# A change to a kernel

A Trainium2 kernel in raw Bass. Each change is traced through the code before it is run; then its result is given, and at the end why.

## The inputs

From the reference program:

~~~python
kernel_name = 'mk_perceiver_d1_seqx_r8_0be8db'
~~~

The reference program's inputs, by name, type and shape:

~~~text
x: float32 [1, 64, 512]
ctx_4096: float32 [1, 6272, 512]
L0_xattn_Wq: float32 [512, 4096]
L0_xattn_bq: float32 [4096]
L0_xattn_Wkv: float32 [512, 2048]
L0_xattn_bkv: float32 [2048]
L0_xattn_Wo: float32 [4096, 512]
L0_xattn_bo: float32 [512]
L0_attn_codes_attn: int32 [4, 512, 512]
L0_attn_scales_attn: float32 [4, 512, 8]
L0_attn_codes_gu: int32 [2, 1792, 512]
L0_attn_scales_gu: float32 [2, 1792, 8]
L0_attn_codes_down: int32 [512, 1792]
L0_attn_scales_down: float32 [512, 28]
L0_attn_lora_A_h: float32 [6, 16, 512]
L0_attn_lora_A_down: float32 [16, 1792]
L0_attn_lora_B_attn: float32 [4, 512, 16]
L0_attn_lora_B_gu: float32 [2, 1792, 16]
L0_attn_lora_B_down: float32 [512, 16]
L0_ffn_W_base: float32 [512, 512]
L0_ffn_b_base: float32 [512]
L0_ffn_enc0: float32 [32, 512]
L0_ffn_enc1: float32 [8, 512]
L0_ffn_coefs0: float32 [3, 512, 32]
L0_ffn_coefs1: float32 [3, 512, 8]
L0_ffn_mask0: bool [3, 512, 32]
L0_ffn_mask1: bool [3, 512, 8]
~~~

## The kernel

This version passes the check below. Parts that the changes do not touch are left out, as marked.

~~~python
from contextlib import ExitStack
import numpy as np
import concourse.bass as bass
from concourse import mybir
ALU = mybir.AluOpType
ACT = mybir.ActivationFunctionType
AX_X = mybir.AxisListType.X
F32 = mybir.dt.float32
F32R = mybir.dt.float32r
I32 = mybir.dt.int32
U16 = mybir.dt.uint16
U8 = mybir.dt.uint8
BF16 = mybir.dt.bfloat16
P = 128
HID = 512
KT = HID // P
TOK = 64
KEYS = 6272
D = 128
NKV = 8
G = 4
NH = NKV * G
ROWS = G * TOK
RT = ROWS // P
CT = 7
CHUNK = CT * P
NCH = KEYS // CHUNK
HALF = CHUNK // 2
SCALE = float(1.0 / np.sqrt(D))
FFN = 1792
FT = FFN // P
RANK = 16
R0, R1, NEXP = 32, 8, 3
RR = R0 + R1
QBLK = 64
NF4 = [-1.0, -0.6961928009986877, -0.5250730514526367, -0.39491748809814453, -0.28444138169288635,
       -0.18477343022823334, -0.09105003625154495, 0.0, 0.07958029955625534, 0.16093020141124725,
       0.24611230194568634, 0.33791524171829224, 0.44070982933044434, 0.5626170039176941,
       0.7229568362236023, 1.0]
TW = 512
def lines_above():
    return [(NF4[p + 1] - NF4[p], NF4[p] - (NF4[p + 1] - NF4[p]) * p) for p in (8, 10, 12, 14)]
def lines_below():
    slopes = [NF4[p] - NF4[p + 1] for p in (0, 2, 4)] + [(NF4[5] - NF4[7]) / 2.0]
    return [(a, -NF4[p] - a * p) for a, p in zip(slopes, (0, 2, 4, 6))]
LINES = lines_above() + lines_below()
ATT_TILES = 4 * KT
GU_COLS = 2 * FFN // TW
GU_TILES = KT * GU_COLS
NT = ATT_TILES + GU_TILES + FT
EXTRA = NT - NCH * NKV
PIECE = CHUNK // 4
PIECES = KT * (CHUNK // PIECE)
PAIR_PIECES = (5, 5, 5, 1)
EPS = 1e-5
HIGHEST = 3.0e38
def split_matmuls(nc, out, hi, lo, rhi, rlo, start=True, stop=True):
    nc.tensor.matmul(out, hi, rhi, start=start, stop=False)
    nc.tensor.matmul(out, hi, rlo, start=False, stop=False)
    return nc.tensor.matmul(out, lo, rhi, start=False, stop=stop)
def wait_apart(eng, sem, value, passed):
    eng.wait_ge(sem, value)
    eng.sem_inc(passed, 1)
def perceiver_block(nc, x, ctx_t, wq, bq, wkv, bk, bv, wo, bo, codes, scales, lora_a, lora_a_down, lora_b,
                    lora_b_down, w_base, b_base, enc, coefs, mask, fourier, ident_in, out):
    with ExitStack() as top:
        def sem(name):
            return top.enter_context(nc.semaphore(name))
        where = {}
        def sb(stack, name, shape, dt):
            handle = stack.enter_context(nc.sbuf_tensor(name, shape, dt))
            where[name] = nc.sbuf_base - 4 * int(np.prod(shape[1:]))
            return handle
        def psum(stack, name, shape):
            return stack.enter_context(nc.psum_tensor(name, shape, F32))
        weights = nc.dram_tensor("expanded_weights", [NT - EXTRA, P, TW], F32).ap()
        four_dram = nc.dram_tensor("folded_fourier", [RR, HID], F32).ap()
        ident = sb(top, "ident", [P, P], F32)
# ... lines 79 to 87 left out
        bk_sb = sb(phase1, "bk_sb", [P, NKV], F32)
        even_hi = sb(phase1, "ctx_even_hi", [P, KT, CHUNK], F32R)
        even_lo = sb(phase1, "ctx_even_lo", [P, KT, CHUNK], F32R)
        prologue(nc, ctx_t, x, wq, bq, wkv, bk, bv, coefs, mask, fourier, ident_in, ident, acc, denom, mins,
                 bv_sb, bk_sb, four_dram, wkv_hi, wkv_lo, q_hi, q_lo, even_hi, even_lo, sem, sb, psum)
        attention_and_tail(nc, ctx_t, codes, scales, weights, wo, bo, lora_a, lora_a_down, lora_b, lora_b_down, w_base,
                           b_base, enc, out, x, four_dram, ident, acc, denom, mins, bk_sb, bv_sb, wkv_hi, wkv_lo,
                           q_hi, q_lo, even_hi, even_lo, where, sem, sb, psum)
        phase1.close()
def prologue(nc, ctx_t, x, wq, bq, wkv, bk, bv, coefs, mask, fourier, ident_in, ident, acc, denom, mins, bv_sb,
             bk_sb, four_dram, wkv_hi, wkv_lo, q_hi, q_lo, ctx_hi, ctx_lo, sem, sb, psum):
    STAGES = 3
    WQ_SLOTS = 4
    NG = NH // 8
    CTX_LOADS = KT // 2
    with ExitStack() as st:
        x_sb = sb(st, "x_in_sb", [TOK, HID], F32)
        w_four = sb(st, "w_four_out", [RR, HID], F32)
        xhat = sb(st, "xhat0", [TOK, HID], F32)
        stats = sb(st, "stats0", [TOK, 6], F32)
        mv = sb(st, "mv0", [TOK, 4], F32)
        xt = sb(st, "xt0", [P, KT, TOK], F32)
        bq_sb = sb(st, "bq_sb", [P, NH], F32)
# ... lines 111 to 130 left out
        def staged(n):
            slot = n % STAGES
            if n < KT:
                return wkv[:, n], stage[:, slot], wkv_hi[:, n], wkv_lo[:, n]
            k = 2 * (n - KT)
            place = stage[:, slot, 0:2 * CHUNK].rearrange("p (k c) -> p k c", k=2)
            return ctx_t[0, k:k + 2].rearrange("k p c -> p k c"), place, ctx_hi[:, k:k + 2], ctx_lo[:, k:k + 2]
        LOADS = KT + CTX_LOADS
        block = st.enter_context(nc.Block())
        @block.sync
        def _(sp):
            sp.dma_start(x_sb[:], x).then_inc(x_in, 16)
            sp.dma_start(ident[:], ident_in).then_inc(x_in, 16)
            for g in range(NG * 2):
                if g == 2:
                    for dst, src in ((bq_sb, bq), (bk_sb, bk), (bv_sb, bv)):
                        sp.dma_start(dst[:], src).then_inc(vecs_in, 16)
                if g >= WQ_SLOTS:
                    sp.wait_ge(q_psum, g - WQ_SLOTS + 1)
                sp.dma_start(wq_sb[:, g % WQ_SLOTS], wq[:, :, g * TW:(g + 1) * TW]).then_inc(
                    wq_in[g % WQ_SLOTS], 16)
            sp.wait_ge(folded_out, 1)
            sp.dma_start(four_dram, w_four[:]).then_inc(four_stored, 16)
            sp.wait_ge(four_stored, 16)
        @block.scalar
        def _(act):
            def load(n):
                src, place, _, _ = staged(n)
                act.dma_start(place, src).then_inc(stage_in[n % STAGES], 16)
            load(0)
            act.wait_ge(var_ready, 1)
            nc.scalar.activation(mv[:, 3:4], mv[:, 2:3], ACT.Sqrt).then_inc(std_ready, 1)
            for n in range(1, STAGES):
                load(n)
            for n in range(LOADS):
                _, place, hi, _ = staged(n)
                act.wait_ge(stage_in[n % STAGES], 16 * (n // STAGES + 1))
                nc.scalar.activation(hi, place, ACT.Copy).then_inc(stage_rounded, 1)
                if n >= 1 and n - 1 + STAGES < LOADS:
                    act.wait_ge(stage_split, n)
                    load(n - 1 + STAGES)
        @block.gpsimd
        def _(pool):
            pool.dma_start(co[:], coefs).then_inc(coef_in, 16)
            pool.dma_start(mk[:], mask).then_inc(coef_in, 16)
            pool.dma_start(four[:], fourier).then_inc(four_in, 16)
            pool.wait_ge(coef_in, 32)
            nc.gpsimd.tensor_copy(cm[:], mk[:]).then_inc(masked, 1)
            pool.wait_ge(masked, 1)
            nc.gpsimd.tensor_tensor(cm[:], cm[:], co[:], ALU.mult).then_inc(masked, 1)
            pool.wait_ge(masked, 2)
            nc.gpsimd.tensor_tensor(ws[:], cm[:, :, 0, :], cm[:, :, 1, :], ALU.add).then_inc(masked, 1)
            pool.wait_ge(masked, 3)
            nc.gpsimd.tensor_tensor(ws[:], ws[:], cm[:, :, 2, :], ALU.add).then_inc(summed, 1)
            nc.gpsimd.memset(acc[:], 0.0)
            nc.gpsimd.memset(denom[:], 0.0)
            nc.gpsimd.memset(mins[:], HIGHEST)
        @block.vector
        def _(dve):
            dve.wait_ge(x_in, 32)
            nc.vector.bn_stats(stats[:], x_sb[:]).then_inc(ln_step, 1)
            dve.wait_ge(ln_step, 1)
            nc.vector.bn_aggr(mv[:, 0:2], stats[:]).then_inc(ln_step, 1)
            dve.wait_ge(ln_step, 2)
            nc.vector.tensor_scalar(mv[:, 2:3], mv[:, 1:2], EPS, None, ALU.add).then_inc(var_ready, 1)
            dve.wait_ge(std_ready, 1)
            nc.vector.reciprocal(mv[:, 2:3], mv[:, 3:4]).then_inc(ln_step, 1)
            dve.wait_ge(ln_step, 3)
            nc.vector.tensor_scalar(xhat[:], x_sb[:], mv[:, 0:1], mv[:, 2:3], ALU.subtract,
                                    ALU.mult).then_inc(xhat_ready, 1)
            dve.wait_ge(xt_psum, 1)
            nc.vector.tensor_copy(xt[:], p_x[:]).then_inc(xt_ready, 1)
            dve.wait_ge(vecs_in, 48)
            def split_stage(n):
                _, place, hi, lo = staged(n)
                dve.wait_ge(stage_rounded, n + 1)
                nc.vector.tensor_tensor(lo, place, hi.bitcast(F32), ALU.subtract).then_inc(stage_split, 1)
            def finish_queries(g):
                dve.wait_ge(q_psum, 2 * g + 2)
                heads = q_f[:, g % 2].rearrange("p (h t) -> p h t", h=8)
                nc.vector.tensor_tensor(heads, p_q[:, g % 2].rearrange("p (h t) -> p h t", h=8),
                                        bq_sb[:, 8 * g:8 * g + 8].unsqueeze(2).broadcast_to([P, 8, TOK]),
                                        ALU.add).then_inc(q_biased, 1)
                dve.wait_ge(q_biased, g + 1)
                two = slice(2 * g, 2 * g + 2)
                q3 = q_f[:, g % 2].rearrange("p (h r) -> p h r", h=2)
                nc.vector.tensor_copy(q_hi[:, two], q3).then_inc(q_rounded, 1)
                dve.wait_ge(q_rounded, g + 1)
                nc.vector.tensor_tensor(q_lo[:, two], q3, q_hi[:, two].bitcast(F32), ALU.subtract)
            for n in range(LOADS):
                split_stage(n)
                if n % 2 == 1:
                    finish_queries(n // 2)
                if n == 0:
                    dve.wait_ge(folded, 1)
                    nc.vector.tensor_scalar(w_four[:], p_w[:], 0.5, None, ALU.mult).then_inc(folded_out, 1)
            finish_queries(NG - 1)
        @block.tensor
        def _(pe):
            pe.wait_ge(xhat_ready, 1)
            for k in range(KT):
                t = nc.tensor.transpose(p_x[:, k, :], xhat[:, k * P:(k + 1) * P], ident[0:TOK, 0:TOK])
            t.then_inc(xt_psum, 1)
            pe.wait_ge(xt_ready, 1)
            pe.wait_ge(summed, 1)
            pe.wait_ge(four_in, 16)
            for k in range(KT):
                m = nc.tensor.matmul(p_w[:], ws[:, k, :], four[:, k, :], start=(k == 0), stop=(k == KT - 1))
            m.then_inc(folded, 1)
            for g in range(2 * NG):
                pe.wait_ge(wq_in[g % WQ_SLOTS], 16 * (g // WQ_SLOTS + 1))
                if g >= 4 and g % 2 == 0:
                    pe.wait_ge(q_biased, g // 2 - 1)
                for h in range(4):
                    col = (g % 2) * 4 * TOK + h * TOK
                    for k in range(KT):
                        m = nc.tensor.matmul(p_q[:, (g // 2) % 2, col:col + TOK],
                                             wq_sb[:, g % WQ_SLOTS, k, h * D:(h + 1) * D], xt[:, k, :],
                                             start=(k == 0), stop=(k == KT - 1))
                m.then_inc(q_psum, 1)
def attention_and_tail(nc, ctx_t, codes, scales, weights, wo, bo, lora_a, lora_a_down, lora_b, lora_b_down, w_base,
                       b_base, enc, out, x, four_dram, ident, acc, denom, mins, bk_sb, bv_sb, wkv_hi, wkv_lo,
                       q_hi, q_lo, even_hi, even_lo, where, sem, sb, psum):
    with ExitStack() as st:
        ctx_st = sb(st, "ctx_st", [P, PIECE], F32)
        ctx_hi = [even_hi, sb(st, "ctx_odd_hi", [P, KT, CHUNK], F32R)]
        ctx_lo = [even_lo, sb(st, "ctx_odd_lo", [P, KT, CHUNK], F32R)]
        v_hi = sb(st, "v_hi", [P, CT, 2 * D], F32R)
        v_lo = sb(st, "v_lo", [P, CT, 2 * D], F32R)
        k_hi = sb(st, "k_hi", [P, CHUNK], F32R)
        k_lo = sb(st, "k_lo", [P, CHUNK], F32R)
        probs = sb(st, "probs", [P, RT, CHUNK], F32)
        pt_hi = sb(st, "pt_hi", [P, CT, ROWS], F32R)
        pt_lo = sb(st, "pt_lo", [P, CT, ROWS], F32R)
        o_t = sb(st, "o_t", [P, ROWS], F32)
        small = sb(st, "drop_and_offsets", [P, RT + 4], F32)
        drop, offsets = small[:, 0:RT], small[:, RT:RT + 4]
        alpha = sb(st, "alpha", [P, 4, RT], F32)
        rowsum = sb(st, "rowsum", [P, 4, RT], F32)
        scale = sb(st, "scale", [P, TW], F32)
        code = sb(st, "code", [P, TW], I32)
        code16 = sb(st, "code16", [P, TW], BF16)
        slots = sb(st, "slots", [P, 7, TW], F32)
        p_kv = psum(st, "p_kv", [P, 2, 512])
        p_s = psum(st, "p_s", [P, 2, 512])
        p_t = psum(st, "p_t", [P, 2, 512])
        p_o = psum(st, "p_o", [P, 512])
        p_ot = psum(st, "p_ot", [P, 512])
        ctx_in, ctx_rounded, ctx_split = sem("ctx_in"), sem("ctx_rounded"), sem("ctx_split")
        kv_psum, kv_rounded, kv_split = sem("kv_psum"), sem("kv_rounded"), sem("kv_split")
        scores_psum, scores_out = sem("scores_psum"), sem("scores_out")
        stat_step, max_ready = sem("stat_step"), sem("max_ready")
        alpha_ready, exp_ready, denom_scaled = sem("alpha_ready"), sem("exp_ready"), sem("denom_scaled")
        pt_psum, pt_rounded, pt_split = sem("pt_psum"), sem("pt_rounded"), sem("pt_split")
        o_psum, o_out, ot_psum, ot_added = sem("o_psum"), sem("o_out"), sem("ot_psum"), sem("ot_added")
        code_in, scale_in = sem("code_in"), sem("scale_in")
        code_narrow, offsets_ready = sem("code_narrow"), sem("offsets_ready")
        act_lines, pool_lines, merged, joined = sem("act_lines"), sem("pool_lines"), sem("merged"), sem("joined")
        scaled, weight_out = sem("scaled"), sem("weight_out")
        pool_passed = sem("pool_passed")
        NB = NCH * NKV
        KV_USES = CT + 4
        ACT_LINES = ((1, 1), (2, 2), (4, 4), (5, 5))
        def v_use(s, h, t):
            return 2 + KV_USES * (4 * s + h // 2) + t
        def k_use(s, h, c):
            return 2 + KV_USES * (4 * s + h // 2) + CT + 2 * (h % 2) + c
        def v_bank(h, t):
            return (h // 2 + t) % 2
        def k_bank(h, c):
            return (h // 2 + 1 + c) % 2
        RING_ODD = 6
        WB = RING_ODD + 4 * (NKV // 2)
        WO_SLOTS = NH // 2
        SLOTS = (NH + NT - EXTRA) // 2
        ITEMS = SLOTS + KT // 2
        GU_FIRST = ATT_TILES
        GU_PAIRS = GU_COLS // 2
        GU_STEPS = GU_PAIRS + 1
        LAST = GU_COLS - 1
        UPPER = slice(TOK, 2 * TOK)
        LOWER = slice(0, TOK)
        SUMMED = range(WO_SLOTS, WO_SLOTS + 3 * KT // 2)
        LAST_I = NB - 1
        def over(name, shape, place, skip=0):
            return nc.alloc_sbuf_tensor_at(name, shape, F32, offset=where[place] + skip)
        ring_odd = over("ring_odd", [P, RING_ODD, 2, TW], "ctx_odd_hi")
        extra = over("extra_tiles", [P, EXTRA, TW], "ctx_odd_hi", RING_ODD * 2 * TW * 4)
        ring_hi = over("ring_hi", [P, KT, 2 * NKV * D], "wkv_hi")
        ring_lo = over("ring_lo", [P, KT, 2 * NKV * D], "wkv_lo")
        def place_in_turn(place, tensors):
            got, skip = [], 0
            for name, shape in tensors:
                got.append(over(name, shape, place, skip))
                skip += -(-4 * int(np.prod(shape[1:])) // 32) * 32
            return got
        row = [TOK, HID]
        turned_rows = [P, KT, TOK]
        ot, qkv_sum, x_sb, bo_sb, x_bo, la, lb_qkv, lb_o, e_qkv = place_in_turn("ctx_even_hi", (
            ("ot", [P, NKV, ROWS]), ("qkv_sum", [P, KT, TW]), ("x_sb", row), ("bo_sb", row), ("x_bo", row),
            ("la", [P, KT, 6 * RANK]), ("lb_qkv", [3 * RANK, HID]), ("lb_o", [RANK, HID]),
            ("e_qkv", [3 * RANK, TOK])))
        lb_gu, lad, en, e_f = place_in_turn("q_hi", (
            ("lb_gu", [RANK, 2, FFN]), ("lad", [P, FT, RANK]), ("en", [P, KT, RR]), ("e_f", [RR, TOK])))
        xa, z, av, zt = place_in_turn("k_hi", (("xa", row), ("z", row), ("av", row), ("zt", turned_rows)))
        y, y_xa, xb, z2, sums, res, at, yt = place_in_turn("v_hi", (
            ("y", row), ("y_xa", row), ("xb", row), ("z2", row), ("sums", row), ("res", row),
            ("at", turned_rows), ("yt", turned_rows)))
        gate, ht = place_in_turn("pt_hi", (("gate", [P, 2, 5, 2 * P]), ("ht", [P, FT, TOK])))
        bb_sb, lb_d, w_four, z2t = place_in_turn("probs", (
            ("bb_sb", row), ("lb_d", [RANK, HID]), ("w_four", [RR, HID]), ("z2t", turned_rows)))
        e_small, = place_in_turn("o_t", (("e_small", [RANK, 4, TOK]),))
        stats, mv, spare = place_in_turn("ctx_st", (
            ("stats", [TOK, 2, 6]), ("mv", [TOK, 2, 4]), ("spare", [P, 8])))
        pb = [p_kv[:, 0], p_kv[:, 1], p_s[:, 0], p_s[:, 1], p_t[:, 0], p_t[:, 1], p_o[:], p_ot[:]]
        WO_BANK, TURN_BANK, RANK_BANK, QKV_BANK, DOWN_BANK = 2, 3, 4, 5, 7
        GU_BANKS = (5, 6)
        w_in = [sem(f"w_in{i}") for i in range(WB)]
        w_used, small_in, late_in = sem("w_used"), sem("small_in"), sem("late_in")
        rows_in, gated_in = sem("rows_in"), sem("gated_in")
        denom_summed, inverted, divided = sem("denom_summed"), sem("inverted"), sem("divided")
        attn_turned, attn_t = sem("attn_turned"), sem("attn_t")
        rows = [(bo_sb[:], bo.partition_broadcast(TOK)), (x_sb[:], x)]
        smalls = [(la[:], lora_a), (lb_qkv[:], lora_b[0:3 * RANK, 0:HID]),
                  (lb_o[:], lora_b[3 * RANK:4 * RANK, 0:HID])]
        gateds = [(lb_gu[:, 0, :], lora_b[4 * RANK:5 * RANK, :]), (lb_gu[:, 1, :], lora_b[5 * RANK:6 * RANK, :]),
                  (lad[:], lora_a_down), (en[:], enc)]
        late = [(lb_d[:], lora_b_down), (bb_sb[:], b_base.partition_broadcast(TOK)), (w_four[:], four_dram)]
        names = {}
        def tile_quarters(n):
            m = n % WB
            if m < RING_ODD:
                return ring_odd[:, m].rearrange("p t (b c) -> p (t b) c", b=2)
            pair, which = divmod(m - RING_ODD, 4)
            slab = ring_hi if which % 2 == 0 else ring_lo
            first = (which // 2 * NKV + 2 * pair) * D
            return slab[:, :, first:first + 2 * D]
        def tile_of(n, j):
            return tile_quarters(n)[:, 2 * j:2 * j + 2]
        def as_quarters(bank):
            return bank.rearrange("p (b c) -> p b c", b=2)
        def tile_number(n, j):
            tile = 2 * n - NH
            pair, k = divmod((tile - GU_FIRST) // 2, KT)
            if tile >= GU_FIRST and pair < GU_PAIRS:
                return GU_FIRST + 2 * KT * pair + KT * j + k
            return tile + j
        def tile_source(n, j):
            if n < WO_SLOTS:
                return wo[2 * n + j]
            if n >= SLOTS:
                return w_base[:, 2 * (n - SLOTS) + j]
            return weights[tile_number(n, j)]
        def step(name):
            if name not in names:
                names[name] = sem(name)
            return names[name]
        block = st.enter_context(nc.Block())
        @block.sync
        def _(sp):
            def load_ctx(s, piece, first=False):
                if not first:
                    sp.wait_ge(ctx_split, PIECES * (s - 1) + piece)
                k, q = piece // 4, piece % 4
                sp.dma_start(ctx_st[:], ctx_t[s, k, :, q * PIECE:(q + 1) * PIECE]).then_inc(ctx_in, 16)
            def codes_of(n, first=False):
                if not first:
                    sp.wait_ge(code_narrow, n)
                sp.dma_start(code[:], codes[n]).then_inc(code_in, 16)
            def scales_of(n, first=False):
                if not first:
                    sp.wait_ge(scaled, n)
                for b in range(2):
                    sp.dma_start(scale[b * QBLK:(b + 1) * QBLK, :],
                                 scales[n, b].partition_broadcast(QBLK)).then_inc(scale_in, 16)
            def load_slot(n):
                if n >= WB:
                    old = n - WB
                    if old in SUMMED:
                        sp.wait_ge(step("qkv_summed"), max(1, old - SUMMED[0] - KT + 1))
                    else:
                        sp.wait_ge(w_used, old + 1 if old < SUMMED[0] else old + 1 - len(SUMMED))
                if WO_SLOTS <= n < SLOTS:
                    sp.wait_ge(weight_out, 16 * (tile_number(n, 1) + 1))
                for j in range(2):
                    sp.dma_start(tile_of(n, j), as_quarters(tile_source(n, j))).then_inc(w_in[n % WB], 16)
            def tile_out(n):
                sp.wait_ge(scaled, n + 1)
                sp.dma_start(weights[n], slots[:, 3, :]).then_inc(weight_out, 16)
# ... lines 420 to 422 left out
            def chunk(s, last):
                piece = 0
                for pair in range(NKV // 2):
                    n = NKV * s + 2 * pair
                    start = n == 0
                    def load(q):
                        if not last and q < PAIR_PIECES[pair]:
                            load_ctx(s + 1, piece + q, start and q == 0)
                    end = last and pair == NKV // 2 - 1
                    load(0)
# ... lines 433 to 437 left out
                    load(3)
                    if not end:
                        codes_of(n + 3)
                    load(4)
                    if last and pair == 0:
                        sp.wait_ge(kv_psum, k_use(s - 1, NKV - 2, 1) + 1)
                        for slot in range(RING_ODD):
                            load_slot(slot)
                    if last:
                        sp.wait_ge(kv_psum, k_use(s, 2 * pair, 1) + 1)
                        for slot in range(RING_ODD + 4 * pair, RING_ODD + 4 * pair + 4):
                            load_slot(slot)
# ... lines 450 to 458 left out
                            load_slot(slot)
                    tile_out(n + 1)
                    scales_of(n + 2)
                    piece += PAIR_PIECES[pair]
            chunk(0, False)
            for s in range(1, NCH - 1):
                chunk(s, False)
            chunk(NCH - 1, True)
            sp.wait_ge(pt_psum, 4 * NB)
            for slot in range(WB + 4, SLOTS):
                if slot == WB + 6:
                    codes_of(NB + 1)
                    scales_of(NB + 1)
                load_slot(slot)
            for dst, src in late:
                sp.dma_start(dst, src).then_inc(late_in, 16)
            for slot in range(SLOTS, ITEMS):
                load_slot(slot)
            sp.wait_ge(step("final"), 1)
            sp.dma_start(out, res[:]).then_inc(step("stored"), 16)
            sp.wait_ge(step("stored"), 16)
        @block.gpsimd
        def _(pool):
            def split_ctx(s, piece, half):
                n, k = PIECES * (s - 1) + piece, piece // 4
                keys = slice(piece % 4 * PIECE, (piece % 4 + 1) * PIECE)
                wait_apart(pool, ctx_rounded, n + 1, pool_passed)
                nc.gpsimd.tensor_tensor(ctx_lo[half][:, k, keys], ctx_st[:], ctx_hi[half][:, k, keys].bitcast(F32),
                                        ALU.subtract).then_inc(ctx_split, 1)
            def narrow(n, first=False):
                wait_apart(pool, code_in, 16 * (n + 1), pool_passed)
                if not first:
                    wait_apart(pool, act_lines, 4 * n, pool_passed)
                    wait_apart(pool, pool_lines, 4 * n, pool_passed)
                nc.gpsimd.tensor_copy(code16[:], code[:]).then_inc(code_narrow, 1)
            def line(j, slot):
                nc.gpsimd.tensor_scalar(slots[:, slot, :], code16[:], LINES[j][0], LINES[j][1], ALU.mult,
                                        ALU.add).then_inc(pool_lines, 1)
            def first_lines(n, first=False):
                wait_apart(pool, code_narrow, n + 1, pool_passed)
                if not first:
                    wait_apart(pool, scaled, n, pool_passed)
                line(0, 0)
                line(6, 6)
                if not first:
                    wait_apart(pool, weight_out, 16 * min(n, NB), pool_passed)
                line(3, 3)
            def last_line(n):
                wait_apart(pool, merged, 6 * n + 1, pool_passed)
                line(7, 1)
            def join(n):
                wait_apart(pool, merged, 6 * n + 6, pool_passed)
                nc.gpsimd.tensor_tensor(slots[:, 0, :], slots[:, 0, :], slots[:, 4, :], ALU.subtract).then_inc(joined, 1)
                wait_apart(pool, scale_in, 32 * (n + 1), pool_passed)
                wait_apart(pool, joined, n + 1, pool_passed)
                place = slots[:, 3, :] if n < NB else extra[:, n - NB, :]
                nc.gpsimd.tensor_tensor(place, slots[:, 0, :], scale[:], ALU.mult).then_inc(scaled, 1)
            def add_rowsum(i, h):
                wait_apart(pool, alpha_ready, i + 1, pool_passed)
                nc.gpsimd.tensor_tensor(denom[:, h, :], denom[:, h, :], alpha[:, h % 4, :], ALU.mult).then_inc(
                    denom_scaled, 1)
                wait_apart(pool, denom_scaled, i + 1, pool_passed)
                wait_apart(pool, exp_ready, 2 * i + 2, pool_passed)
                nc.gpsimd.tensor_tensor(denom[:, h, :], denom[:, h, :], rowsum[:, h % 4, :], ALU.add).then_inc(
                    denom_summed, 1)
            for k, (j, _) in enumerate(ACT_LINES):
                m = nc.gpsimd.memset(offsets[:, k:k + 1], LINES[j][1])
            m.then_inc(offsets_ready, 1)
            narrow(0, True)
            first_lines(0, True)
            def chunk(s, par, last):
                piece = 0
                for pair in range(NKV // 2):
                    n = NKV * s + 2 * pair
                    def split(q):
                        if not last and q < PAIR_PIECES[pair]:
                            split_ctx(s + 1, piece + q, 1 - par)
                    end = last and pair == NKV // 2 - 1
                    last_line(n)
# ... lines 538 to 548 left out
                    if end:
                        wait_apart(pool, rows_in, 16 * len(rows), pool_passed)
                        nc.gpsimd.tensor_tensor(x_bo[:], x_sb[:], bo_sb[:], ALU.add).then_inc(step("x_bo"), 1)
                    join(n + 1)
                    first_lines(n + 2)
                    split(4)
                    piece += PAIR_PIECES[pair]
            chunk(0, 0, False)
            for s2 in range(0, NCH // 2 - 1):
# ... lines 558 to 568 left out
        def _(pe):
            def project_keys(bank, half, h, c, k):
                cols = slice(h * D, (h + 1) * D)
                keys = slice(c * HALF, (c + 1) * HALF)
                m = split_matmuls(nc, p_kv[:, bank, 0:HALF], wkv_hi[:, k, cols], wkv_lo[:, k, cols],
                                  ctx_hi[half][:, k, keys], ctx_lo[half][:, k, keys],
                                  start=(k == 0), stop=(k == KT - 1))
                if k == KT - 1:
                    m.then_inc(kv_psum, 1)
            def static_first(i):
                return isinstance(i, int) and i == 0
            def turn_output(i):
                pe.wait_ge(o_out, i + 1)
                if not static_first(i):
                    pe.wait_ge(ot_added, i)
                for r in range(RT):
                    m = nc.tensor.transpose(p_ot[:, r * D:(r + 1) * D], o_t[:, r * P:(r + 1) * P], ident[:])
                m.then_inc(ot_psum, 1)
            def turn_probs(i, c, skip):
                if c == 0:
                    pe.wait_ge(exp_ready, 2 * i + 2)
                if not skip:
                    pe.wait_ge(pt_split, 4 * i + c - 1)
                for t in range(2 * c, min(2 * c + 2, CT)):
                    for r in range(RT):
                        col = (t % 2) * ROWS + r * P
                        m = nc.tensor.transpose(p_t[:, c % 2, col:col + P], probs[:, r, t * P:(t + 1) * P], ident[:])
                m.then_inc(pt_psum, 1)
            def scores(i, h, kuse, static):
                for c in range(2):
                    pe.wait_ge(kv_split, kuse + c + 1)
                    for r in range(RT):
                        bank = p_s[:, r, 0:HALF] if c == 0 else p_kv[:, k_bank((h - 1) % NKV, r), 0:HALF]
                        if c == 0 and not static:
                            pe.wait_ge(scores_out, 4 * i - 3 + r)
                        m = split_matmuls(nc, bank, q_hi[:, h, r * P:(r + 1) * P],
                                          q_lo[:, h, r * P:(r + 1) * P], k_hi[:, c * HALF:(c + 1) * HALF],
                                          k_lo[:, c * HALF:(c + 1) * HALF])
                        m.then_inc(scores_psum, 1)
            def values(s, h, half):
                for t in range(CT):
                    if t < 2:
                        pe.wait_ge(scores_out, 4 * (NKV * s + h) + 4)
                    pe.wait_ge(kv_split, v_use(s, h, t) - 1)
                    cols = slice((NKV + h) * D, (NKV + h + 2) * D)
                    for k in range(KT):
                        keys = slice(t * P, (t + 1) * P)
                        m = split_matmuls(nc, p_kv[:, v_bank(h, t), 0:2 * D], ctx_hi[half][:, k, keys],
                                          ctx_lo[half][:, k, keys], wkv_hi[:, k, cols], wkv_lo[:, k, cols],
                                          start=(k == 0), stop=(k == KT - 1))
                    m.then_inc(kv_psum, 1)
            def prev_values(s, h):
                i = NKV * s + h - 1
# ... lines 622 to 633 left out
            HALVES = (LOWER, UPPER)
            def stream(bank, lhs, first, last=False, upper_done=False):
                n = used[0]
                used[0] += 1
                pe.wait_ge(w_in[n % WB], 32 * (n // WB + 1))
                for j in range(2):
                    m = nc.tensor.matmul(as_quarters(bank[HALVES[j], :]), lhs[j], tile_of(n, j), start=first,
                                         stop=(last or (upper_done and j == 1)))
                m.then_inc(w_used, 1)
            def turn(name, src, dst):
                for k in range(KT):
                    m = nc.tensor.transpose(dst[:, k * TOK:(k + 1) * TOK], src[:, k * P:(k + 1) * P],
                                            ident[0:TOK, 0:TOK])
                m.then_inc(step(f"{name}_turned"), 1)
            def into_rank(dst, lhs, rhs, name):
                for k in range(len(lhs)):
                    m = nc.tensor.matmul(dst, lhs[k], rhs[k], start=(k == 0), stop=(k == len(lhs) - 1))
                m.then_inc(step(name), 1)
            wo_psum, qkv_psum, down_psum = pb[WO_BANK], pb[QKV_BANK], pb[DOWN_BANK]
            def turn_attention(h):
                pe.wait_ge(divided, h + 1)
                if h >= 2:
                    pe.wait_ge(attn_t, h - 1)
                for r in range(RT):
                    m = nc.tensor.transpose(pb[h % 2][:, r * P:(r + 1) * P], acc[:, h, r, :], ident[:])
                m.then_inc(attn_turned, 1)
            def project_out(h):
                pe.wait_ge(attn_t, h + 1)
                for g in range(0, G, 2):
                    stream(wo_psum, [ot[:, h, (g + j) * TOK:(g + j + 1) * TOK] for j in range(2)], h + g == 0,
                           h == NKV - 1 and g == G - 2)
            def block_work(s, h, half, first, last):
                i = NKV * s + h
                first = first and h == 0
# ... lines 668 to 688 left out
                if nh == 0:
                    pe.wait_ge(ctx_split, PIECES * (s + 1))
                pe.wait_ge(kv_split, k_use(s, h, 0) - 1)
                pe.wait_ge(scores_out, 4 * i + 4)
                for k in range(KT):
                    project_keys(k_bank(h, 0), nhalf, nh, 0, k)
                turn_probs(i, 0, first)
                if not first:
                    turn_output(i - 1)
                pe.wait_ge(kv_split, k_use(s, h, 1) - 1)
                project_keys(k_bank(h, 1), nhalf, nh, 1, 0)
                turn_probs(i, 1, first)
# ... lines 701 to 757 left out
            def turn_gated(c):
                pe.wait_ge(step("h_ready"), c + 1)
                if c >= 2:
                    pe.wait_ge(step("h_t"), c - 1)
                for j in range(2 if c < GU_PAIRS else 1):
                    m = nc.tensor.transpose(pb[c % 2][:, j * P:(j + 1) * P], gate[:, c % 2, 4, j * P:(j + 1) * P],
                                            ident[:])
                m.then_inc(step("h_turned"), 1)
# ... lines 766 to 800 left out
            def low_down(first, last):
                for t in range(first, last):
                    m = nc.tensor.matmul(pb[RANK_BANK][0:RANK, 0:TOK], lad[:, t], ht[:, t], start=(t == 0),
                                         stop=(t == FT - 1))
                return m
# ... lines 806 to 833 left out
                stream(wo_psum, [z2t[:, 2 * n + j] for j in range(2)], n == 0, upper_done=(n == KT // 2 - 1))
            pe.wait_ge(step("e_f"), 1)
            nc.tensor.matmul(wo_psum[LOWER, :], e_f[:], w_four[:], start=False, stop=True).then_inc(step("f_psum"), 1)
        @block.scalar
        def _(act):
            def round_kv(use, dst, src, bias=None):
                act.wait_ge(kv_psum, use + 1)
                nc.scalar.activation(dst, src, ACT.Identity, bias=0.0 if bias is None else bias).then_inc(kv_rounded, 1)
            def round_keys(use, bank, nh, c):
                round_kv(use, k_hi[:, c * HALF:(c + 1) * HALF], p_kv[:, bank, 0:HALF], bk_sb[:, nh:nh + 1])
            def round_values(s, h, t):
                round_kv(v_use(s, h, t), v_hi[:, t], p_kv[:, v_bank(h, t), 0:2 * D])
            def round_probs(i, c):
                act.wait_ge(pt_psum, 4 * i + c + 1)
                n = min(2, CT - 2 * c)
                nc.scalar.activation(pt_hi[:, 2 * c:2 * c + n, :].rearrange("p t q -> p (t q)"),
                                     p_t[:, c % 2, 0:n * ROWS], ACT.Copy).then_inc(pt_rounded, 1)
            def output_out(i):
                act.wait_ge(o_psum, i + 1)
                nc.scalar.activation(o_t[:], p_o[:, 0:ROWS], ACT.Copy).then_inc(o_out, 1)
            def round_ctx(s, h, par, q, last):
                if last or q >= PAIR_PIECES[h // 2]:
                    return
                piece = sum(PAIR_PIECES[:h // 2]) + q
                act.wait_ge(ctx_in, 16 * (PIECES * s + piece + 1))
                keys = slice(piece % 4 * PIECE, (piece % 4 + 1) * PIECE)
                nc.scalar.activation(ctx_hi[1 - par][:, piece // 4, keys], ctx_st[:], ACT.Copy).then_inc(ctx_rounded, 1)
            def lines(n, first=False):
                act.wait_ge(code_narrow, n + 1)
                if not first:
                    act.wait_ge(joined, n)
                for k, (j, slot) in enumerate(ACT_LINES):
                    nc.scalar.activation(slots[:, slot, :], code16[:], ACT.Identity, bias=offsets[:, k:k + 1],
                                         scale=LINES[j][0]).then_inc(act_lines, 1)
            def load_table(function, place):
                nc.scalar.activation(spare[:, place:place + 1], ident[:, 0:1], function)
            def root(n):
                act.wait_ge(step(f"variance{n}"), 1)
                nc.scalar.activation(mv[:, n, 3:4], mv[:, n, 2:3], ACT.Sqrt).then_inc(step(f"deviation{n}"), 1)
            def divide(h):
                act.wait_ge(inverted, h + 1)
                act.wait_ge(ot_added, (NCH - 1) * NKV + h + 1)
                for r in range(RT):
                    m = nc.scalar.activation(acc[:, h, r, :], acc[:, h, r, :], ACT.Copy, scale=denom[:, h, r:r + 1])
                m.then_inc(divided, 1)
            def block_work(s, h, half, first, last):
                i = NKV * s + h
                par = h % 4
                now = 0 if half else 3
                act.wait_ge(max_ready, i + 1)
                nc.scalar.activation(alpha[:, par, :], drop, ACT.Exp).then_inc(alpha_ready, 1)
                for r in range(RT):
                    nc.scalar.activation(probs[:, r, :], probs[:, r, :], ACT.Exp, bias=mins[:, h, r, now:now + 1],
                                         scale=-1.0, accum_out=rowsum[:, par, r:r + 1]).then_inc(exp_ready, 1)
                    if r == 0 and h % 2 == 0:
                        round_values(s, h, 0)
                if not (first and h == 0):
                    output_out(i - 1)
                if h % 2 == 0:
                    for t in range(1, CT):
                        round_values(s, h, t)
                        if t == 1:
                            round_ctx(s, h, half, 0, last)
                else:
                    round_ctx(s, h, half, 3, last)
                if last and h == NKV - 1:
                    divide(h - 2)
# ... lines 901 to 904 left out
                nh = (h + 1) % NKV
                round_keys(k_use(s, h, 0), k_bank(h, 0), nh, 0)
                for c in range(2):
                    round_probs(i, c)
                if h % 2 == 0:
                    round_ctx(s, h, half, 1, last)
                round_keys(k_use(s, h, 1), k_bank(h, 1), nh, 1)
                for c in range(2, 4):
                    round_probs(i, c)
                round_ctx(s, h, half, 2 if h % 2 == 0 else 4, last)
                if last and h >= 2:
                    divide(h - 2)
                lines(i + 1)
            act.wait_ge(offsets_ready, 1)
            for c in range(2):
                round_keys(c, k_bank(NKV - 1, c), 0, c)
# ... lines 921 to 939 left out
            for c in range(GU_STEPS):
                w = 2 * P if c < GU_PAIRS else P
                act.wait_ge(step("gu_psum"), c + 1)
                if c >= 2:
                    act.wait_ge(step("one_plus"), c - 1)
                nc.scalar.activation(gate[:, c % 2, 0, 0:w], pb[GU_BANKS[c % 2]][:, 0:w], ACT.Exp,
                                     scale=-1.0).then_inc(step("exp_gate"), 1)
# ... lines 947 to 949 left out
        def _(dve):
            def split_kv(use, dst, src, hi, bias=None):
                dve.wait_ge(kv_rounded, use + 1)
                if bias is None:
                    nc.vector.tensor_tensor(dst, src, hi.bitcast(F32), ALU.subtract).then_inc(kv_split, 1)
                else:
                    nc.vector.scalar_tensor_tensor(dst, src, bias, hi.bitcast(F32), ALU.add,
                                                   ALU.subtract).then_inc(kv_split, 1)
            def split_keys(use, bank, nh, c):
                keys = slice(c * HALF, (c + 1) * HALF)
                split_kv(use, k_lo[:, keys], p_kv[:, bank, 0:HALF], k_hi[:, keys], bk_sb[:, nh:nh + 1])
            def split_probs(i, c):
                dve.wait_ge(pt_rounded, 4 * i + c + 1)
                n = min(2, CT - 2 * c)
                nc.vector.tensor_tensor(pt_lo[:, 2 * c:2 * c + n, :].rearrange("p t q -> p (t q)"),
                                        p_t[:, c % 2, 0:n * ROWS],
                                        pt_hi[:, 2 * c:2 * c + n, :].rearrange("p t q -> p (t q)").bitcast(F32),
                                        ALU.subtract).then_inc(pt_split, 1)
            def add_output(i, h):
                dve.wait_ge(alpha_ready, i + 1)
                dve.wait_ge(ot_psum, i + 1)
                par = h % 4
                for r in range(RT):
                    m = nc.vector.scalar_tensor_tensor(acc[:, h, r, :], acc[:, h, r, :], alpha[:, par, r:r + 1],
                                                       p_ot[:, r * D:(r + 1) * D], ALU.mult, ALU.add)
                m.then_inc(ot_added, 1)
            def score_stats(i, h, half):
                now = 0 if half else 3
                for c in range(2):
# ... lines 979 to 987 left out
                dve.wait_ge(stat_step, i + 1)
                nc.vector.tensor_tensor(drop, mins[:, h, :, now], mins[:, h, :, 3 - now], ALU.subtract).then_inc(
                    max_ready, 1)
            def larger(slot, other):
                nc.vector.tensor_tensor(slots[:, slot, :], slots[:, slot, :], slots[:, other, :], ALU.max).then_inc(merged, 1)
            def larger_or_zero(slot, other):
                nc.vector.scalar_tensor_tensor(slots[:, slot, :], slots[:, slot, :], 0.0, slots[:, other, :], ALU.max,
                                               ALU.max).then_inc(merged, 1)
# ... lines 996 to 1015 left out
            def invert(h):
                dve.wait_ge(denom_summed, (NCH - 1) * NKV + h + 1)
                nc.vector.reciprocal(denom[:, h, :], denom[:, h, :]).then_inc(inverted, 1)
            def attention_t(h):
                dve.wait_ge(attn_turned, h + 1)
                nc.vector.tensor_scalar(ot[:, h, :], pb[h % 2][:, 0:ROWS], bv_sb[:, h:h + 1], None,
                                        ALU.add).then_inc(attn_t, 1)
            pairs = KT // 2
            def sum_quarters(n):
                return qkv_sum[:, 2 * n:2 * n + 2].rearrange("p t (b c) -> p (t b) c", b=2)
            def sum_q_k(n):
                q, k = WO_SLOTS + n, WO_SLOTS + pairs + n
                for p in (q, k):
                    dve.wait_ge(w_in[p % WB], 32 * (p // WB + 1))
                nc.vector.tensor_tensor(sum_quarters(n), tile_quarters(q), tile_quarters(k),
                                        ALU.add).then_inc(step("q_k_summed"), 1)
            def sum_v(n):
                p = WO_SLOTS + 2 * pairs + n
                dst = sum_quarters(n)
                dve.wait_ge(step("q_k_summed"), n + 1)
                dve.wait_ge(w_in[p % WB], 32 * (p // WB + 1))
                nc.vector.tensor_tensor(dst, dst, tile_quarters(p), ALU.add).then_inc(step("qkv_summed"), 1)
            def add_halves(dst, bank, other, name):
                nc.vector.tensor_tensor(dst[:], bank[UPPER, :], other[:], ALU.add).then_inc(step(name), 1)
                dve.wait_ge(step(name), 1)
            def norm(n, rows, dst, meanwhile=None):
                dve.wait_ge(step(f"rows{n}"), 1)
                nc.vector.bn_stats(stats[:, n], rows).then_inc(step(f"moments{n}"), 1)
                dve.wait_ge(step(f"moments{n}"), 1)
                nc.vector.bn_aggr(mv[:, n, 0:2], stats[:, n]).then_inc(step(f"mean{n}"), 1)
                dve.wait_ge(step(f"mean{n}"), 1)
                nc.vector.tensor_scalar(mv[:, n, 2:3], mv[:, n, 1:2], EPS, None, ALU.add).then_inc(step(f"variance{n}"), 1)
                if meanwhile:
                    meanwhile()
                dve.wait_ge(step(f"deviation{n}"), 1)
                nc.vector.reciprocal(mv[:, n, 2:3], mv[:, n, 3:4]).then_inc(step(f"inverse{n}"), 1)
                dve.wait_ge(step(f"inverse{n}"), 1)
                nc.vector.tensor_scalar(dst, rows, mv[:, n, 0:1], mv[:, n, 2:3], ALU.subtract,
                                        ALU.mult).then_inc(step(f"normed{n}"), 1)
            def turned(name, dst, bank):
                dve.wait_ge(step(f"{name}_turned"), 1)
                nc.vector.tensor_copy(dst[:], bank[:, 0:KT * TOK].rearrange("p (k t) -> p k t", k=KT)).then_inc(
                    step(f"{name}_t"), 1)
            def block_work(s, h, half, first, last):
                i = NKV * s + h
                score_stats(i, h, half)
# ... lines 1062 to 1156 left out
            def gated_t(c):
                dve.wait_ge(step("h_turned"), c + 1)
                bank = pb[c % 2]
                if c < GU_PAIRS:
                    for j in range(2):
                        m = nc.vector.tensor_copy(
                            ht[:, 4 * c:4 * c + 4, :].rearrange("p (i j) t -> p j i t", j=2)[:, j],
                            bank[:, j * P:(j + 1) * P].rearrange("p (i t) -> p i t", i=2))
                else:
                    m = nc.vector.tensor_copy(ht[:, 4 * c:4 * c + 2, :],
                                              bank[:, 0:P].rearrange("p (i t) -> p i t", i=2))
                m.then_inc(step("h_t"), 1)
# ... lines 1169 to 1208 left out
def fourier_matrix(n):
    t = np.arange(n)
    rows = np.zeros((n, n))
    rows[0] = 1.0 / np.sqrt(n)
    for f in range(1, (n - 1) // 2 + 1):
        rows[2 * f - 1] = np.sqrt(2.0 / n) * np.cos(2 * np.pi * f * t / n)
        rows[2 * f] = np.sqrt(2.0 / n) * np.sin(2 * np.pi * f * t / n)
    rows[n - 1] = (1.0 - 2.0 * (t % 2)) / np.sqrt(n)
    return rows.astype(np.float32)
def kernel(**inputs):
# ... lines 1219 to 1223 left out
    def k_tiles(m):
        return m.reshape(-1, P, m.shape[1]).transpose(1, 0, 2)
    def weight_tiles(m):
        o, i = m.shape
        return m.T.reshape(i // P, P, o // TW, TW).transpose(0, 2, 1, 3).reshape(-1, P, TW)
    def scale_tiles(m):
        o, b = m.shape
        return m.T.reshape(b // 2, 2, o // TW, TW).transpose(0, 2, 1, 3).reshape(-1, 2, TW)
    def all_tiles(f, att, gate_up, down):
        both = gate_up.reshape(2, GU_COLS, TW // 2, -1).transpose(1, 0, 2, 3).reshape(GU_COLS, TW, -1)
        return _np.concatenate([f(m) for m in att] + [f(m) for m in both] + [f(down)])
# ... lines 1235 to 1268 left out
    for name, m in laid.items():
        m = _np.ascontiguousarray(m)
        arrays[f"in_{name}"] = m
        args.append(nc.dram_tensor(f"in_{name}", m.shape, _mybir.dt.from_np(m.dtype), kind="ExternalInput").ap())
    args.append(nc.dram_tensor("out_x", (TOK, HID), _mybir.dt.float32, kind="ExternalOutput").ap())
# ... lines 1274 to 1277 left out
~~~

## The check

Each version is built for the chip and then run in the instruction-level simulator with its race detector on. The run must end, and the outputs must be finite and agree with the reference within bounds. A version can fail by a data race, a semaphore race, a deadlock, NaN or inf, wrong values, a read of memory that it has not written, or a refusal by the build. The simulator fills memory that was never written with NaN and refuses most reads of bytes that still belong to an earlier tile. The race detector takes semaphore waits and drains, with what follows from them, as order. Queue order serves between TensorE's matmuls and transposes, except in the row-tile case below; on another engine it does not order a compute instruction's write after an earlier compute instruction's read, whatever the distance. It also counts as data races, when nothing orders them, two engines on one PSUM bank and 32-partition quadrant, reads included; two matmuls from different row tiles of one tiling mode into one bank and quadrant; and two Pool instructions in which different Q7 cores both read or both write the same 16 partitions, the cores being counted from each operand's start partition. A wait on an engine's compute instruction covers its earlier compute instructions. Most reads of SBUF or PSUM bytes last written under another tensor's name are refused, padding included.

## Change 1, to the kernel above

~~~diff
--- before.py
+++ after.py
@@ -49,9 +49,8 @@
 GU_TILES = KT * GU_COLS
 NT = ATT_TILES + GU_TILES + FT
 EXTRA = NT - NCH * NKV
-PIECE = CHUNK // 4
-PIECES = KT * (CHUNK // PIECE)
-PAIR_PIECES = (5, 5, 5, 1)
+PIECES = KT
+PAIR_PIECES = (2, 1, 1, 0)
 EPS = 1e-5
 HIGHEST = 3.0e38
 def split_matmuls(nc, out, hi, lo, rhi, rlo, start=True, stop=True):
@@ -252,7 +251,7 @@
                        b_base, enc, out, x, four_dram, ident, acc, denom, mins, bk_sb, bv_sb, wkv_hi, wkv_lo,
                        q_hi, q_lo, even_hi, even_lo, where, sem, sb, psum):
     with ExitStack() as st:
-        ctx_st = sb(st, "ctx_st", [P, PIECE], F32)
+        sb(st, "small_rows", [P, 224], F32)
         ctx_hi = [even_hi, sb(st, "ctx_odd_hi", [P, KT, CHUNK], F32R)]
         ctx_lo = [even_lo, sb(st, "ctx_odd_lo", [P, KT, CHUNK], F32R)]
         v_hi = sb(st, "v_hi", [P, CT, 2 * D], F32R)
@@ -276,7 +275,8 @@
         p_t = psum(st, "p_t", [P, 2, 512])
         p_o = psum(st, "p_o", [P, 512])
         p_ot = psum(st, "p_ot", [P, 512])
-        ctx_in, ctx_rounded, ctx_split = sem("ctx_in"), sem("ctx_rounded"), sem("ctx_split")
+        ctx_in = [sem(f"ctx_in{k}") for k in range(KT)]
+        ctx_rounded, ctx_split = sem("ctx_rounded"), sem("ctx_split")
         kv_psum, kv_rounded, kv_split = sem("kv_psum"), sem("kv_rounded"), sem("kv_split")
         scores_psum, scores_out = sem("scores_psum"), sem("scores_out")
         stat_step, max_ready = sem("stat_step"), sem("max_ready")
@@ -314,6 +314,7 @@
         LAST_I = NB - 1
         def over(name, shape, place, skip=0):
             return nc.alloc_sbuf_tensor_at(name, shape, F32, offset=where[place] + skip)
+        ctx_raw = [over("ctx_even_raw", [P, KT, CHUNK], "ctx_even_lo"), over("ctx_odd_raw", [P, KT, CHUNK], "ctx_odd_lo")]
         ring_odd = over("ring_odd", [P, RING_ODD, 2, TW], "ctx_odd_hi")
         extra = over("extra_tiles", [P, EXTRA, TW], "ctx_odd_hi", RING_ODD * 2 * TW * 4)
         ring_hi = over("ring_hi", [P, KT, 2 * NKV * D], "wkv_hi")
@@ -340,7 +341,7 @@
         bb_sb, lb_d, w_four, z2t = place_in_turn("probs", (
             ("bb_sb", row), ("lb_d", [RANK, HID]), ("w_four", [RR, HID]), ("z2t", turned_rows)))
         e_small, = place_in_turn("o_t", (("e_small", [RANK, 4, TOK]),))
-        stats, mv, spare = place_in_turn("ctx_st", (
+        stats, mv, spare = place_in_turn("small_rows", (
             ("stats", [TOK, 2, 6]), ("mv", [TOK, 2, 4]), ("spare", [P, 8])))
         pb = [p_kv[:, 0], p_kv[:, 1], p_s[:, 0], p_s[:, 1], p_t[:, 0], p_t[:, 1], p_o[:], p_ot[:]]
         WO_BANK, TURN_BANK, RANK_BANK, QKV_BANK, DOWN_BANK = 2, 3, 4, 5, 7
@@ -389,10 +390,9 @@
         @block.sync
         def _(sp):
             def load_ctx(s, piece, first=False):
-                if not first:
-                    sp.wait_ge(ctx_split, PIECES * (s - 1) + piece)
-                k, q = piece // 4, piece % 4
-                sp.dma_start(ctx_st[:], ctx_t[s, k, :, q * PIECE:(q + 1) * PIECE]).then_inc(ctx_in, 16)
+                if s >= 2:
+                    sp.wait_ge(kv_psum, k_use(s - 2, NKV - 2, 1) + 1)
+                sp.dma_start(ctx_raw[s % 2][:, piece], ctx_t[s, piece]).then_inc(ctx_in[piece], 16)
             def codes_of(n, first=False):
                 if not first:
                     sp.wait_ge(code_narrow, n)
@@ -480,11 +480,9 @@
         @block.gpsimd
         def _(pool):
             def split_ctx(s, piece, half):
-                n, k = PIECES * (s - 1) + piece, piece // 4
-                keys = slice(piece % 4 * PIECE, (piece % 4 + 1) * PIECE)
-                wait_apart(pool, ctx_rounded, n + 1, pool_passed)
-                nc.gpsimd.tensor_tensor(ctx_lo[half][:, k, keys], ctx_st[:], ctx_hi[half][:, k, keys].bitcast(F32),
-                                        ALU.subtract).then_inc(ctx_split, 1)
+                wait_apart(pool, ctx_rounded, PIECES * (s - 1) + piece + 1, pool_passed)
+                nc.gpsimd.tensor_tensor(ctx_lo[half][:, piece], ctx_raw[half][:, piece],
+                                        ctx_hi[half][:, piece].bitcast(F32), ALU.subtract).then_inc(ctx_split, 1)
             def narrow(n, first=False):
                 wait_apart(pool, code_in, 16 * (n + 1), pool_passed)
                 if not first:
@@ -855,9 +853,9 @@
                 if last or q >= PAIR_PIECES[h // 2]:
                     return
                 piece = sum(PAIR_PIECES[:h // 2]) + q
-                act.wait_ge(ctx_in, 16 * (PIECES * s + piece + 1))
-                keys = slice(piece % 4 * PIECE, (piece % 4 + 1) * PIECE)
-                nc.scalar.activation(ctx_hi[1 - par][:, piece // 4, keys], ctx_st[:], ACT.Copy).then_inc(ctx_rounded, 1)
+                act.wait_ge(ctx_in[piece], 16 * (s + 1))
+                nc.scalar.activation(ctx_hi[1 - par][:, piece], ctx_raw[1 - par][:, piece], ACT.Copy).then_inc(
+                    ctx_rounded, 1)
             def lines(n, first=False):
                 act.wait_ge(code_narrow, n + 1)
                 if not first:
~~~

### Trace

**Step 1. Hunks in order.**
- Constants: `PIECE` goes, `PIECES` falls from 16 to `KT` = 4, and `PAIR_PIECES` becomes (2, 1, 1, 0).
- `ctx_st` becomes an unnamed-handle allocation `small_rows`, [P, 224] F32.
- `ctx_in` becomes four semaphores, one per k.
- `ctx_raw` is new: F32 views placed over `ctx_even_lo` and `ctx_odd_lo`.
- `stats, mv, spare` move their base name to `small_rows`.
- `load_ctx` writes a whole [128, 896] k-slab into `ctx_raw[s % 2]`. It loses its wait on `ctx_split` and gains one on `kv_psum` for s >= 2.
- `split_ctx` (Pool) subtracts from `ctx_raw` into `ctx_lo`, the same bytes.
- `round_ctx` (ScalarE) reads `ctx_raw` and waits on `ctx_in[piece]`.

**Step 2. Space and addresses.** CHUNK = 7·128 = 896 and the old PIECE was 224, so `small_rows` keeps ctx_st's 896 bytes per partition. Its tenants take 64 + 32 + 32 bytes. `over` uses `where[place]`, and `sb` fills that for both `ctx_even_lo` (passed down through `where`) and `ctx_odd_lo`, which is allocated before `ctx_raw` is formed. Each is 4·896·4 = 14336 bytes, a multiple of 32, and the raw views have the same shape. No SBUF growth results.

**Step 3. Do the piece counts agree across engines?** 2 + 1 + 1 + 0 = 4 = PIECES. ScalarE numbers pieces by `sum(PAIR_PIECES[:h // 2]) + q`. Pair 0 gives q = 0 and q = 1, both in the even block h = 0: pieces 0 and 1. Pair 1 gives piece 2 at h = 2, pair 2 gives piece 3 at h = 4, and pair 3 gives none. Calls with q = 3 or 4 return. Pool and sync use `piece += PAIR_PIECES[pair]`, giving starts 0, 2, 3, 4. Their calls for q = 1 and 2 (and Pool's q = 0) are in left-out lines; five pieces per pair needed all of them before.

Pool waits `PIECES * (s - 1) + piece + 1`: for s = 1, values 1 to 4; for s = 3, 9 to 12; for s = 6, 21 to 24. ScalarE's increments come in the same order. The PE wait `ctx_split, PIECES * (s + 1)` at nh == 0 asks for 4 at the end of chunk 0 and 24 at the end of chunk 5, exactly what Pool has given.

**Step 4. Can a `ctx_in` wait be met by the wrong DMA?** At chunk s, ScalarE waits `16 * (s + 1)` on `ctx_in[piece]`; the load for chunk s + 1 is the (s + 1)-th increment of 16 there. The Trainium skill's DMA page warns that two in-flight DMAs on one semaphore can fill each other's count. Take piece 3: its load for chunk 1 is consumed by ScalarE in block (0, 4). The load for chunk 2 is behind `kv_psum >= k_use(0, 6, 1) + 1` = 2 + 33 + 7 + 1 + 1 = 44. The PE reaches that projection only after `pe.wait_ge(kv_split, k_use(s, h, 1) - 1)`, which needs VectorE splits after ScalarE's `kv_rounded` in blocks past h = 4. ScalarE has therefore passed the 16 wait first. One DMA per semaphore is in flight, so these waits stay exact. The same chain holds for s = 6.

**Step 5. Does the DMA overwrite slabs still being read?** The load of chunk s lands on the lo bytes of chunk s - 2. Their readers are the PE's `project_keys` and `values`. Block h projects head nh = h + 1, so block 6 projects head 7, the final key use of that chunk; block 7 projects head 0 from the other half. Within a pair, `v_use` is +0..6 and `k_use` is +7..10, so values for h = 6 precede `k_use(s - 2, 6, 1)` in `kv_psum` order. The increment sits on the matmul with k == KT - 1, and the wait covers earlier TensorE work. For s = 2 the bytes are `even_lo` from the prologue, last read at count 44. For s = 1 the odd bytes had no attention reader; prologue tensors under them precede the second Block, as they did for `ctx_st`. This place is ordered.

**Step 6. The removed `ctx_split` wait: what did it protect?** It kept the single `ctx_st` from being overwritten before Pool read it. Now each piece has its own slab. Pool's and ScalarE's accesses of chunk s - 2 come before the PE's: Pool → `ctx_split` → PE → `kv_psum` → DMA, with ScalarE ahead of Pool by `ctx_rounded`. ScalarE's next write to `ctx_hi[1 - par]` follows the DMA, hence also follows the PE's and Pool's reads of `ctx_hi`.

**Step 7. In-place subtract and names.** ScalarE reads raw, last written by the DMA under `ctx_odd_raw`. Pool reads raw after `ctx_rounded`, so its write cannot race ScalarE's read. Pool writes the same addresses under `ctx_odd_lo`, and the PE reads that name after `ctx_split`. Does anybody read raw after Pool's write without a fresh DMA? `ctx_in[piece]` at 16(s + 1) forces the reload. Chunk 0's `ctx_even_lo` is written in the prologue under its own name, and `ctx_even_raw` first appears at s = 2. Each element is read and written at one address, with partition start 0, so each Q7 core stays in its own 16 partitions. Operands are all SBUF, the output F32R as before.

**Step 8. Deadlock over the new wait?** At pair 0 of chunk s, sync has just finished `tile_out(8s - 1)`, which needs `scaled >= 8s`. That tile needs `lines(8s - 1)`, issued at the end of ScalarE block (s - 1, 6), after `round_keys(k_use(s - 1, 6, 1), ...)`. That call itself waited for the very `kv_psum` value. The new wait is already met, so it closes no cycle. Later pieces ask for the same value.

**Step 9. Tail aliases.** `ring_odd` (24576) plus two extra tiles (4096) fill odd hi and lo, 28672 bytes. The ring loads wait on `k_use(s - 1, NKV - 2, 1) + 1` with s = 6, past all odd uses. Even-side tenants come to 28416 bytes in 28672, and chunk 6 was the last raw load there. `small_rows` has no earlier user, so dropping the ctx traffic there only removes hazards. Whether left-out lines still name `ctx_st` or `PIECE` cannot be seen.

**Step 10. Weighing.** No fault was found. The riskiest new access is the DMA into `ctx_raw[s % 2]` over lo slabs that the PE has been reading; `sp.wait_ge(kv_psum, k_use(s - 2, NKV - 2, 1) + 1)` closes it. Second is the in-place subtract, closed by the `ctx_rounded` wait. The forecast is a pass, with residual doubt over left-out lines.

Verdict before the run: it passes the check (chance of passing: 89 in 100).

### Result

The version passed the check. It also gave the right result on a Trainium2 chip.

## Why change 1 passed

A near version failed with a semaphore race:

~~~text
SemaphoreRace: SP (I-386) increments semaphore 127:ctx_in from 16 to 32 and is not ordered after Activation (I-11023)'s wait for it >= 16, which can be met by SP (I-383) (incremented it to 16) and also by this update: on hardware the wait may pass after either.
~~~

From that version to this one:

~~~diff
--- before.py
+++ after.py
@@ -276,5 +276,6 @@
         p_o = psum(st, "p_o", [P, 512])
         p_ot = psum(st, "p_ot", [P, 512])
-        ctx_in, ctx_rounded, ctx_split = sem("ctx_in"), sem("ctx_rounded"), sem("ctx_split")
+        ctx_in = [sem(f"ctx_in{k}") for k in range(KT)]
+        ctx_rounded, ctx_split = sem("ctx_rounded"), sem("ctx_split")
         kv_psum, kv_rounded, kv_split = sem("kv_psum"), sem("kv_rounded"), sem("kv_split")
         scores_psum, scores_out = sem("scores_psum"), sem("scores_out")
@@ -392,5 +393,5 @@
                 if s >= 2:
                     sp.wait_ge(kv_psum, k_use(s - 2, NKV - 2, 1) + 1)
-                sp.dma_start(ctx_raw[s % 2][:, piece], ctx_t[s, piece]).then_inc(ctx_in, 16)
+                sp.dma_start(ctx_raw[s % 2][:, piece], ctx_t[s, piece]).then_inc(ctx_in[piece], 16)
             def codes_of(n, first=False):
                 if not first:
@@ -853,5 +854,5 @@
                     return
                 piece = sum(PAIR_PIECES[:h // 2]) + q
-                act.wait_ge(ctx_in, 16 * (PIECES * s + piece + 1))
+                act.wait_ge(ctx_in[piece], 16 * (s + 1))
                 nc.scalar.activation(ctx_hi[1 - par][:, piece], ctx_raw[1 - par][:, piece], ACT.Copy).then_inc(
                     ctx_rounded, 1)
~~~

The easiest place to break was the count of landed slabs. The old wait on `ctx_split` held each load until Pool had finished with `ctx_st`, so one shared `ctx_in` had one DMA in flight. That wait is gone, and with s = 1 `load_ctx` waits for nothing, so slab loads can be in flight together.

The near version kept one `ctx_in`. Its message has SP I-386 raising it from 16 to 32 without order after Activation I-11023's wait for >= 16, which I-383 was meant to meet. These are likely pieces 0 and 1 of chunk 1. The Trainium skill (DMA: Bandwidth & Descriptors) gives the deciding rule: up to 16 engines each add 1 independently, so two DMAs in flight on one semaphore can fill each other's count. ScalarE could then round a slab that has not fully landed.

Here `.then_inc(ctx_in[piece], 16)` and `act.wait_ge(ctx_in[piece], 16 * (s + 1))` give each slab its own count. Reuse is ordered too: for s >= 2 the load waits on `k_use(s - 2, NKV - 2, 1) + 1`, 44 for s = 2, which the PE reaches only after ScalarE's rounding in block 6, past its last `ctx_in` wait of that chunk, in block 4. The same wait protects the slab's old readers.

The trace in hindsight. The forecast was right. Step 4 decided it: it asked whether a wrong DMA could meet a `ctx_in` wait and followed `kv_psum` back through `kv_split` to ScalarE. Steps 5 and 7 closed the overwrite and the in-place subtract. Recounting 44, the `ctx_split` values 4 and 24, and 24576 + 4096 = 28672 confirms them.

Step 3 leaned on left-out load and split calls for q = 1 and 2, and step 9 left open whether hidden lines still name `ctx_st` or `PIECE`. The pass settles both.

To carry over. When a staging buffer is split so that several DMAs may be in flight and each slot is waited for by itself, check that each in-flight slot has its own semaphore, and that a slot's next load is ordered after the consumer's previous wait on it or after the increments which that wait counted.
